# A change to a kernel

A Trainium2 kernel in raw Bass. Each change is traced through the code before it is run; then its result is given, and at the end why.

## The inputs

From the reference program:

~~~python
kernel_name = 'mk_decoder_postln_d2_seqx_r4_3dc8ec'
~~~

The reference program's inputs, by name, type and shape:

~~~text
x: float32 [2, 1024, 256]
ctx_1024: float32 [2, 154, 256]
mask_BxSxS2_bf0: bool [2, 1024, 154]
mask_Bx1xSxS2_ik1: int32 [2, 1, 1024, 154]
L0_attn_w_kv_down: float32 [256, 128]
L0_attn_w_kv_up: float32 [128, 2048]
L0_attn_w_q: float32 [256, 1024]
L0_attn_w_out: float32 [1024, 256]
L0_xattn_Wq: float32 [256, 256]
L0_xattn_bq: float32 [256]
L0_xattn_Wk: float32 [256, 256]
L0_xattn_bk: float32 [256]
L0_xattn_Wv: float32 [256, 256]
L0_xattn_bv: float32 [256]
L0_xattn_Wo: float32 [256, 256]
L0_xattn_bo: float32 [256]
L0_ffn_W1: float32 [1024, 256]
L0_ffn_b1: float32 [1024]
L0_ffn_W2: float32 [256, 1024]
L0_ffn_b2: float32 [256]
L0_ffn_scale: float32 []
L1_attn_Wq: float32 [256, 128]
L1_attn_Wk: float32 [256, 128]
L1_attn_Wg1: float32 [256, 16]
L1_attn_Wg2: float32 [16, 128]
L1_attn_Wv: float32 [256, 256]
L1_attn_Wg: float32 [256, 256]
L1_attn_bg: float32 [256]
L1_attn_Wo: float32 [256, 256]
L1_xattn_Wv: float32 [16, 16]
L1_xattn_Wk: float32 [16, 16]
L1_xattn_Wq: float32 [16, 16]
L1_xattn_Wo: float32 [256, 256]
L1_xattn_bo: float32 [256]
L1_ffn_router_w: float32 [256, 8]
L1_ffn_router_b: float32 [8]
L1_ffn_w1: float32 [8, 256, 512]
L1_ffn_b1: float32 [8, 512]
L1_ffn_w2: float32 [8, 512, 256]
L1_ffn_b2: float32 [8, 256]
~~~

## The kernel

This version passes the check below. Parts that the changes do not touch are left out, as marked.

~~~python
import concourse.bass as bass
# ... lines 2 to 7 stand in the diff
ALU = mybir.AluOpType
ACT = mybir.ActivationFunctionType
AX = mybir.AxisListType.X
P = 128
B, S, D = 2, 1024, 256
CTX = 154
KT = D // P
TILES = B * S // P
SEQ_TILES = S // P
HEADS = 16
EPS = 1e-5
BANK = 512
NEG = -1e30
EXPERTS, TOP = 8, 2
CAPACITY = -(-5 * B * S * TOP // (4 * EXPERTS))
class Links:
    def __init__(self, engine, sem, base=0):
        self.engine, self.sem, self.base, self.n = engine, sem, base, 0
    def after(self, instruction):
        instruction.then_inc(self.sem, 1)
        self.n += 1
        self.engine.wait_ge(self.sem, self.base + self.n)
def wait(engine, sem, n):
    if not isinstance(n, int) or n > 0:
        engine.wait_ge(sem, n)
def rounds(engine, n, body):
    body(0, True, n == 1)
    if n > 2:
        with engine.Fori(1, n - 1) as i:
            body(i, False, False)
    if n > 1:
        body(n - 1, False, True)
class Core:
    def __init__(self, nc, stack):
        self.nc = nc
        self.stack = stack
        def sb(name, shape, dt=F32):
            return stack.enter_context(nc.sbuf_tensor(name, shape, dt))
        self.x = sb("x_tok", [P, TILES, D])
        self.xT = sb("x_chan", [P, KT, B * S])
        self.ctxT = sb("ctx_chan", [P, KT, B, CTX])
        self.ident = sb("ident", [P, P])
        self.ident_bf = sb("ident_bf", [P, P], BF16)
        self.ones_row = sb("ones_row", [1, P])
        self.stats = sb("ln_stats", [P, TILES, 6])
# ... lines 53 to 57 left out
        rows = EXPERTS * CAPACITY
        self.by_expert = nc.dram_tensor("rows_by_expert", (rows + TOP * B * S, D), F32).ap()
        self.y_by_expert = nc.dram_tensor("results_by_expert", (rows, D), F32).ap()
        self.ln_sems = [self.sem("ln_" + n) for n in ("dve_steps", "var_ready", "rstd_ready", "x_ready", "xT_in_psum",
                                                      "xT_copied", "stored")]
        self.zeroed = self.sem("rows_zeroed")
    def sem(self, name):
        return self.stack.enter_context(self.nc.semaphore(name))
def constants_and_loads(core, d):
    nc = core.nc
    with ExitStack() as st:
# ... lines 69 to 72 left out
        def _(sp):
            sp.dma_start(core.xT[:, :, :], d["x_chan"].rearrange("(k p) n -> p k n", p=P)).then_inc(loaded, 16)
# ... lines 75 to 79 left out
            sp.dma_start(core.by_expert[0:rows, :].rearrange("(t p) c -> p t c", p=P),
                         core.zeros[:, :].rearrange("p (o c) -> p o c", o=1).to_broadcast([P, rows // P, D])).then_inc(core.zeroed, 16)
            sp.wait_ge(loaded, 48)
        @block.gpsimd
        def _(pool):
# ... lines 85 to 87 left out
            step.after(nc.gpsimd.memset(core.ident[:, :], 0.0))
            step.after(nc.gpsimd.affine_select(out=core.ident[:, :], in_=core.ident[:, :], compare_op=ALU.not_equal,
                                               fill=1.0, base=0, pattern=[[-1, P]], channel_multiplier=1))
            step.after(nc.gpsimd.tensor_copy(core.ident_bf[:, :], core.ident[:, :]))
            step.after(nc.gpsimd.memset(core.zeros[:, :], 0.0))
def layer_norm(core, nth, out=None):
    nc = core.nc
    RING = 4
    GROUP = 4
    COPIES = TILES // GROUP * KT
    s_dve, var_ready, rstd_ready, x_ready, xT_in_psum, xT_copied, stored = core.ln_sems
    with ExitStack() as st:
        ring = st.enter_context(nc.psum_tensor(f"ln{nth}_xT_psum", [P, RING, BANK], F32))
        block = st.enter_context(nc.Block())
        @block.vector
        def _(dve):
            step = Links(dve, s_dve, nth)
            for t in range(TILES):
                last = nc.vector.bn_aggr(core.mean_var[:, t, :], core.stats[:, t, :])
            step.after(last)
            nc.vector.tensor_scalar(core.var_eps[:, :], core.mean_var[:, :, 1], EPS, None, ALU.add).then_inc(var_ready, 1)
            dve.wait_ge(rstd_ready, nth + 1)
            for t in range(TILES):
                nc.vector.tensor_scalar(core.x[:, t, :], core.x[:, t, :], core.mean_var[:, t, 0:1],
                                        core.rstd[:, t:t + 1], ALU.subtract, ALU.mult).then_inc(x_ready, 1)
        @block.gpsimd
        def _(pool):
            pool.wait_ge(var_ready, nth + 1)
            nc.gpsimd.tensor_tensor(core.rstd[:, :], core.var_eps[:, :], core.minus_half[:, :], ALU.pow).then_inc(rstd_ready, 1)
        if out is not None:
            @block.sync
            def _(sp):
# ... lines 120 to 124 left out
                sp.wait_ge(stored, 16 * (TILES // GROUP))
            return
        @block.tensor
        def _(pe):
            for g in range(TILES // GROUP):
                for k in range(KT):
                    n = g * KT + k
                    if n >= RING:
                        pe.wait_ge(xT_copied, COPIES * nth + n - RING + 1)
                    for i in range(GROUP):
                        pe.wait_ge(x_ready, TILES * nth + GROUP * g + i + 1)
                        last = nc.tensor.transpose(ring[:, n % RING, i * P:(i + 1) * P],
                                                   core.x[:, GROUP * g + i, k * P:(k + 1) * P], core.ident[:, :])
                    last.then_inc(xT_in_psum, 1)
        @block.scalar
        def _(act):
            for g in range(TILES // GROUP):
                for k in range(KT):
                    n = g * KT + k
                    act.wait_ge(xT_in_psum, COPIES * nth + n + 1)
                    nc.scalar.activation(core.xT[:, k, g * BANK:(g + 1) * BANK], ring[:, n % RING, :],
                                         ACT.Copy).then_inc(xT_copied, 1)
def latent_attention(core, d):
    nc = core.nc
# ... lines 149 to 168 stand in the diff
        def sem(n):
            return core.sem("mla_" + n)
        w_down = sb("w_down", [P, KT, RANK])
        w_q = sb("w_q", [P, KT, P])
        w_k = sb("w_k", [P, P])
# ... lines 174 to 423 stand in the diff
    HH = HEADS // 2
    HB = 3
    SB = 3
    REST = CTX - P
    RH = 4
    VW = HH * (DH + 1)
    SCALE = DH ** -0.5
    UNITS = [(b, half) for b in range(B) for half in range(2)]
    NU = len(UNITS)
    CHUNK = BANK // P
    BLOCKS = [(h, None) for h in range(HH)] + [(None, r) for r in range(HH // RH)]
    NCH = -(-len(BLOCKS) // CHUNK)
    def by_dve(c):
        return c == 1
    ACT_CHUNKS = NCH - 1
    with ExitStack() as st:
        def sb(n, shape, dt=F32):
            return st.enter_context(nc.sbuf_tensor(f"{name}_{n}", shape, dt))
        def ps(n, shape):
            return st.enter_context(nc.psum_tensor(f"{name}_{n}", shape, F32))
        def sem(n):
            return core.sem(f"{name}_{n}")
        w = {n: sb("w" + n, [P, KT, D]) for n in "qkvo"}
# ... lines 447 to 452 left out
        v = sb("v_tok", [P, B, 2, HH * (VW + DH + 1)])
# ... lines 454 to 456 left out
        kT = sb("k_chan", [P, KT, B * CTX])
        qT = sb("q_chan", [P, B, KT, P])
        s_max = sb("s_max", [P, HB * SB])
        SLOTS = HB * SB
        p_tok = sb("exps_tok", [P, 2, SLOTS * CTX])
        ctx_rest = sb("ctx_rest", [P, KT, B, RH * REST])
        pT = sb("exps_key", [P, 2, len(BLOCKS), P])
        inv_sum = sb("inv_sum", [P, HEADS])
        y = sb("y_tok", [P, D])
        yT = sb("y_chan", [P, KT, P])
        scores = ps("scores", [P, SB, BANK])
        tpose = ps("tpose", [P, 2, BANK])
        outp = ps("outp", [P, 2, HH, DH + 1])
        q_ps = ps("q_psum", [P, KT, P])
        fin = ps("fin", [P, 2, D])
        w_loaded, mask_loaded, setup = sem("w_loaded"), sem("mask_loaded"), sem("setup")
        wz = sem("w_zero")
        kv_done, kv_copied, kv_heads = sem("kv_done"), sem("kv_copied"), sem("kv_heads")
        q_done, q_copied, qk_done, sub_done, exp_done = sem("q_done"), sem("q_copied"), sem("qk_done"), sem("sub_done"), sem("exp_done")
        t_done, copied_act, copied_dve, pv_done = sem("t_done"), sem("pT_by_act"), sem("pT_by_dve"), sem("pv_done")
        y_done, yT_done, yT_copied, out_done, sum_done, s_dve = (sem("y_done"), sem("yT_done"), sem("yT_copied"),
                                                                 sem("out_done"), sem("sum_done"), sem("dve_steps"))
        mask_ready, bias_added, v_ready = sem("mask_ready"), sem("bias_added"), sem("v_ready")
        block = st.enter_context(nc.Block())
        WD = len(w) if not block_diagonal else 1 + 3 * D // DH
        def copy_chunk(copy, u, c):
            first = c * CHUNK
# ... lines 484 to 488 left out
        def _(sp):
            sp.dma_start(mask_raw[:, :, :], d[name + "_mask"].rearrange("b (t p) c -> p (b t) c", p=P)).then_inc(mask_loaded, 16)
            if block_diagonal:
                sp.wait_ge(wz, 3)
                for n in "kqv":
                    for h in range(HEADS):
                        r = h * DH % P
                        sp.dma_start(w[n][r:r + DH, h * DH // P, h * DH:(h + 1) * DH], d[f"{name}_W{n}"]).then_inc(w_loaded, 16)
# ... lines 497 to 609 left out
            def pv(i, u):
                b, half = UNITS[u]
                wait(pe, copied_act, (i * NU + u + 1) * ACT_CHUNKS)
                wait(pe, copied_dve, i * NU + u + 1)
                if half == 0:
                    wait(pe, y_done, i * B + b)
                for n, (h, r) in enumerate(BLOCKS):
                    rows = P if r is None else RH * REST
                    value = v[:, b, half, h * VW:(h + 1) * VW] if r is None else v_rest[:, b, half, r, :]
                    last = nc.tensor.matmul(outp[:, half, :, :].rearrange("p h c -> p (h c)"), pT[0:rows, u % 2, n, :],
                                            value, start=(n == 0), stop=(n == len(BLOCKS) - 1))
                last.then_inc(pv_done, 1)
            def project(i, b):
                wait(pe, y_done, i * B + b + 1)
                for k in range(KT):
                    last = nc.tensor.transpose(fin[:, 0, k * P:(k + 1) * P], y[:, k * P:(k + 1) * P], core.ident[:, :])
                last.then_inc(yT_done, 1)
                wait(pe, yT_copied, i * B + b + 1)
                wait(pe, sum_done, i * B + b)
                for k in range(KT):
                    last = nc.tensor.matmul(fin[:, 1, :], yT[:, k, :], w["o"][:, k, :], start=(k == 0), stop=(k == KT - 1))
                last.then_inc(out_done, 1)
# ... lines 632 to 683 left out
            def copies(i, u):
                for c in range(NCH):
                    if by_dve(c):
                        continue
                    act.wait_ge(t_done, (i * NU + u) * NCH + c + 1)
                    wait(act, pv_done, i * NU + u - 1)
                    copy_chunk(nc.scalar.copy, u, c).then_inc(copied_act, 1)
# ... lines 691 to 749 left out
            def copies(i, u):
                for c in range(NCH):
                    if by_dve(c):
                        dve.wait_ge(t_done, (i * NU + u) * NCH + c + 1)
                        wait(dve, pv_done, i * NU + u - 1)
                        copy_chunk(nc.vector.tensor_copy, u, c).then_inc(copied_dve, 1)
            def normalise(i, b, step):
                dve.wait_ge(pv_done, i * NU + 2 * b + 2)
                step.after(nc.vector.reciprocal(inv_sum[:, :], by_head[:, :, DH]))
                wait(dve, yT_done, i * B + b)
                nc.vector.tensor_tensor(y[:, :].rearrange("p (h e) -> p h e", h=HEADS), by_head[:, :, 0:DH],
                                        inv_sum[:, :].rearrange("p (h o) -> p h o", o=1).to_broadcast([P, HEADS, DH]),
                                        ALU.mult).then_inc(y_done, 1)
# ... lines 763 to 795 left out
def lora_ffn(core, d):
# ... lines 797 to 799 left out
    LORA, FIRST = 16, 1
    NP = LORA // 4
    BLOCKS = S // BANK
# ... lines 803 to 806 left out
    RING = 4
    with ExitStack() as st:
        def sb(n, shape, dt=F32):
            return st.enter_context(nc.sbuf_tensor("ffn_" + n, shape, dt))
        def sem(n):
            return core.sem("ffn_" + n)
# ... lines 813 to 822 left out
        ring = st.enter_context(nc.psum_tensor("ffn_ring", [P, RING, BANK], F32))
        outp = st.enter_context(nc.psum_tensor("ffn_out", [P, 2, BANK], F32))
        w_loaded, tok_loaded, tok_ready = sem("w_loaded"), sem("tok_loaded"), sem("tok_ready")
        outer_done, w_ready = sem("outer_done"), sem("w_ready")
        up_done, gelu_done, out_done, sum_done = sem("up_done"), sem("gelu_done"), sem("out_done"), sem("sum_done")
# ... lines 828 to 926 left out
def gated_linear_attention(core, d):
    nc = core.nc
    DK = D // 2 // HEADS
    DV = D // HEADS
    GATE_NORM = 16.0
    SCALE = DK ** -0.5
    R = 16
    G = B * S // BANK
    PER = 2
    UNITS = [(e, b) for e in range(PER) for b in range(B)]
    NU = len(UNITS)
    with ExitStack() as st:
        def sb(n, shape, dt=F32):
            return st.enter_context(nc.sbuf_tensor("gla_" + n, shape, dt))
        def sem(n):
            return core.sem("gla_" + n)
        w_q, w_k = sb("w_q", [P, KT, P]), sb("w_k", [P, KT, P])
        w_g1, w_g2 = sb("w_g1", [P, KT, R]), sb("w_g2", [R, P])
        w_v, w_g, w_o = sb("w_v", [P, KT, D]), sb("w_g", [P, KT, D]), sb("w_o", [P, KT, D])
# ... lines 946 to 948 left out
        qT, kT = sb("q_chan", [P, B * S]), sb("k_chan", [P, B * S])
# ... lines 950 to 957 left out
        on = sb("o_norm", [P, TILES, D])
        mu, var, rs = sb("o_mean", [P, TILES * HEADS]), sb("o_var", [P, TILES * HEADS]), sb("o_rstd", [P, TILES * HEADS])
        half = sb("minus_half", [P, TILES * HEADS])
        gT = sb("gated_chan", [P, 2, KT, P])
        ring = st.enter_context(nc.psum_tensor("gla_ring", [P, 4, BANK], F32))
        o_ps = st.enter_context(nc.psum_tensor("gla_o", [P, 2, BANK], F32))
        fin = st.enter_context(nc.psum_tensor("gla_fin", [P, 2, BANK], F32))
        w_loaded, setup, s_dve = sem("w_loaded"), sem("setup"), sem("dve_steps")
        proj_done, proj_copied = sem("proj_done"), sem("proj_copied")
# ... lines 967 to 971 left out
        oT_done, gT_done, out_done, sum_done = sem("oT_done"), sem("gT_done"), sem("out_done"), sem("sum_done")
# ... lines 973 to 1025 left out
            def project(t):
                pe.wait_ge(gT_done, t + 1)
                if t >= 2:
                    pe.wait_ge(sum_done, t - 1)
                for k in range(KT):
                    last = nc.tensor.matmul(fin[:, t % 2, 0:D], gT[:, t % 2, k, :], w_o[:, k, :],
                                            start=(k == 0), stop=(k == KT - 1))
                last.then_inc(out_done, 1)
# ... lines 1034 to 1141 left out
def expert_ffn(core, d):
    nc = core.nc
    E, K, F = EXPERTS, TOP, 512
    CAP = CAPACITY
# ... lines 1146 to 1148 left out
    PER = 2
# ... lines 1150 to 1153 left out
    with ExitStack() as st:
        def sb(n, shape, dt=F32):
            return st.enter_context(nc.sbuf_tensor("moe_" + n, shape, dt))
        def sem(n):
            return core.sem("moe_" + n)
        w_r = sb("w_router", [P, KT, E])
        b_r = sb("b_router", [1, E])
        before = sb("before", [P, P])
# ... lines 1162 to 1183 left out
        route = st.enter_context(nc.psum_tensor("moe_route", [P, BANK], F32))
# ... lines 1185 to 1187 left out
        r_loaded, setup, s_dve, logits_done, shifted, exp_done, chosen_done, rank_done, rows_ready = (
            sem(n) for n in ("r_loaded", "setup", "dve_steps", "logits_done", "shifted", "exp_done", "chosen_done",
                             "rank_done", "rows_ready"))
        x_loaded = [sem(f"x_loaded{m}") for m in range(PER)]
        scattered, w_loaded, tp_done, tp_copied, up_done, gelu_done, dn_done, dn_copied, stored = (
            sem(n) for n in ("scattered", "w_loaded", "tp_done", "tp_copied", "up_done", "gelu_done",
                             "dn_done", "dn_copied", "stored"))
# ... lines 1195 to 1399 left out
        core = Core(nc, stack)
# ... lines 1401 to 1436 left out
~~~

## The check

Each version is built for the chip and then run in the instruction-level simulator with its race detector on. The run must end, and the outputs must be finite and agree with the reference within bounds. A version can fail by a data race, a semaphore race, a deadlock, NaN or inf, wrong values, a read of memory that it has not written, or a refusal by the build. The simulator fills memory that was never written with NaN and refuses most reads of bytes that still belong to an earlier tile.

## Change 1, to the kernel above

~~~diff
--- before.py
+++ after.py
@@ -2,6 +2,7 @@
 from concourse import mybir
 from contextlib import ExitStack
 F32 = mybir.dt.float32
+F32R = mybir.dt.float32r
 BF16 = mybir.dt.bfloat16
 I32 = mybir.dt.int32
 U8 = mybir.dt.uint8
@@ -149,20 +150,54 @@
     DH, RANK = 64, P
     PAIRS = HEADS * DH // P
     SCALE = DH ** -0.5
-    Q_GROUPS = B * S // BANK
-    GROUPS = 3 * Q_GROUPS
+    GROUPS = S // BANK
     UNITS = [(b, t, h) for b in range(B) for t in range(SEQ_TILES) for h in range(2)]
     NU = len(UNITS)
+    HALF = NU // B
     CHUNK = BANK // P
-    CHUNKS = [(u, c) for u, (b, t, h) in enumerate(UNITS) for c in range((t + CHUNK) // CHUNK)]
-    NC = len(CHUNKS)
-    first_chunk = [min(i for i, (v, _) in enumerate(CHUNKS) if v == u) for u in range(NU)] + [NC]
     def blocks(u):
         return UNITS[u][1] + 1
-    def by_dve(i):
-        return i % 3 == 2
-    dve_before = [sum(by_dve(j) for j in range(i)) for i in range(NC + 1)]
-    act_before = [i - dve_before[i] for i in range(NC + 1)]
+    def chunks(u):
+        return -(-blocks(u) // CHUNK)
+    PROJECTIONS = [(what, g) for what in "qkv" for g in range(GROUPS)]
+    def step_uses(u, first, last):
+        before = [("T", u, c) for c in range(chunks(u))]
+        n = (u % HALF - 1) // 2
+        if u % 2 == 1 and n < len(PROJECTIONS) and not (last and u >= HALF):
+            what, g = PROJECTIONS[n]
+            before.append((what, 1 - u // HALF, g))
+        after = []
+        if u % 2 == 1 and not (first and u < 2):
+            after.append(("Y", (u - 2) % NU))
+        if u % 2 == 0 and not (first and u < 4):
+            after.append(("O", (u - 3) % NU))
+        return before, after
+    def by_act(use, n):
+        return use[0] in "qkY" or (use[0] == "T" and n % 3 != 2) or (use[0] == "v" and use[2] == 0)
+    def by_dve(use, n):
+        return use[0] in "qkO" or (use[0] == "T" and n % 3 == 2) or (use[0] == "v" and use[2] == 1)
+    class Variant:
+        def __init__(self, first, last):
+            self.steps = [step_uses(u, first, last) for u in range(NU)]
+            self.uses = [use for step in self.steps for part in step for use in part]
+            if not last and len(self.uses) % 2:
+                self.uses.append(("pad",))
+            self.act = [0]
+            self.dve = [0]
+            t = 0
+            self.number = {}
+            self.readers = {}
+            for n, use in enumerate(self.uses):
+                self.number[use] = n
+                readers = (False, False) if use == ("pad",) else (by_act(use, t), by_dve(use, t))
+                self.readers[use] = readers
+                t += use[0] == "T"
+                self.act.append(self.act[-1] + readers[0])
+                self.dve.append(self.dve[-1] + readers[1])
+    FIRST, MIDDLE, LAST = Variant(True, False), Variant(False, False), Variant(False, True)
+    PRO = [(what, 0, g) for what, g in PROJECTIONS]
+    PRO_ACT = sum(by_act(use, 0) for use in PRO)
+    PRO_DVE = sum(by_dve(use, 0) for use in PRO)
     with ExitStack() as st:
         def sb(n, shape, dt=F32):
             return st.enter_context(nc.sbuf_tensor("mla_" + n, shape, dt))
@@ -174,250 +209,334 @@
         w_v = sb("w_v", [P, P])
         w_out = sb("w_out", [P, PAIRS, D])
         latT = sb("latent_chan", [P, B * S])
-        qT = sb("q_chan", [P, B * S])
-        kT = sb("k_chan", [P, B * S])
+        q_split = sb("q_split", [P, 2, B * S], F32R)
+        k_high = sb("k_high", [P, 2, B * S], F32R)
+        k_low = sb("k_low", [P, 2, B * S], F32R)
         v = sb("v_tok", [P, TILES, 2, DH + 1])
         causal = sb("causal", [P, P], BF16)
         causal32 = sb("causal32", [P, P])
         p_tok = sb("exps_tok", [P, 2, S])
         pT = sb("exps_key", [P, 2, SEQ_TILES, P])
-        y = sb("y_tok", [P, TILES, HEADS * DH])
-        yT = sb("y_chan", [P, 2, PAIRS, P])
+        y = sb("y_tok", [P, TILES, P])
+        yT = sb("y_chan", [P, 2, P])
         neg_max = sb("neg_max", [P, 4])
         row_max = sb("row_max", [P, 4])
         inv_sum = sb("inv_sum", [P, 2])
         scores = st.enter_context(nc.psum_tensor("mla_scores", [P, 4, BANK], F32))
-        tpose = st.enter_context(nc.psum_tensor("mla_tpose", [P, 2, BANK], F32))
+        ring = st.enter_context(nc.psum_tensor("mla_ring", [P, 2, BANK], F32))
         outp = st.enter_context(nc.psum_tensor("mla_outp", [P, 2, BANK], F32))
-        w_loaded, w_used, setup = sem("w_loaded"), sem("w_used"), sem("setup")
-        wd_loaded, lat_done, lat_copied = sem("wd_loaded"), sem("lat_done"), sem("lat_copied")
-        proj_done, proj_act, proj_dve = sem("proj_done"), sem("proj_by_act"), sem("proj_by_dve")
-        qk_done, max_done, exp_done, t_done = sem("qk_done"), sem("max_done"), sem("exp_done"), sem("t_done")
-        copied_act, copied_dve, pv_done, y_done = sem("pT_by_act"), sem("pT_by_dve"), sem("pv_done"), sem("y_done")
-        s_dve = sem("dve_steps")
-        yT_done, yT_copied, out_done, sum_done = sem("yT_done"), sem("yT_copied"), sem("out_done"), sem("sum_done")
+        w_loaded, w_used, setup, s_dve = sem("w_loaded"), sem("w_used"), sem("setup"), sem("dve_steps")
+        wd_loaded, wo_loaded, lat_done, lat_copied = sem("wd_loaded"), sem("wo_loaded"), sem("lat_done"), sem("lat_copied")
+        filled, act_read, dve_read = sem("ring_filled"), sem("ring_read_act"), sem("ring_read_dve")
+        qk_done, max_done, exp_done = sem("qk_done"), sem("max_done"), sem("exp_done")
+        pv_done, y_done, sum_done = sem("pv_done"), sem("y_done"), sem("sum_done")
         block = st.enter_context(nc.Block())
+        class Round:
+            def __init__(self, i, first, last):
+                self.i, self.first, self.last = i, first, last
+                self.v = FIRST if first else LAST if last else MIDDLE
+                m = None if first else i - 1
+                self.uses = len(PRO) if first else len(PRO) + len(FIRST.uses) + m * len(MIDDLE.uses)
+                self.act = PRO_ACT if first else PRO_ACT + FIRST.act[-1] + m * MIDDLE.act[-1]
+                self.dve = PRO_DVE if first else PRO_DVE + FIRST.dve[-1] + m * MIDDLE.dve[-1]
+            def bank(self, use):
+                return (len(PRO) + self.v.number[use]) % 2
+            def pair_of(self, use):
+                early = use in (("O", NU - 3), ("Y", NU - 1), ("O", NU - 1))
+                return self.i - 1 if early else self.i
+            def wait_filled(self, engine, use):
+                engine.wait_ge(filled, self.uses + self.v.number[use] + 1)
+            def wait_free(self, engine, use):
+                n = self.v.number[use] - 1
+                if n >= 0:
+                    engine.wait_ge(act_read, self.act + self.v.act[n])
+                    engine.wait_ge(dve_read, self.dve + self.v.dve[n])
+                else:
+                    engine.wait_ge(act_read, self.act)
+                    engine.wait_ge(dve_read, self.dve)
         @block.sync
         def _(sp):
             sp.dma_start(w_down[:, :, :], d["L0_attn_w_kv_down"].rearrange("(k p) n -> p k n", p=P)).then_inc(wd_loaded, 16)
-            with sp.Fori(0, PAIRS) as i:
-                sp.wait_ge(w_used, i)
-                sp.dma_start(w_q[:, :, :], d["w_q_pairs"][i]).then_inc(w_loaded, 16)
-                sp.dma_start(w_k[:, :], d["w_kv_up_pairs"][i]).then_inc(w_loaded, 16)
-                sp.dma_start(w_v[:, :], d["w_kv_up_pairs"][i + PAIRS]).then_inc(w_loaded, 16)
-            sp.dma_start(w_out[:, :, :], d["L0_attn_w_out"].rearrange("(k p) n -> p k n", p=P)).then_inc(wd_loaded, 16)
+            def weights(j, first, last):
+                if not first:
+                    sp.wait_ge(w_used, j * B)
+                sp.dma_start(w_q[:, :, :], d["w_q_pairs"][j]).then_inc(w_loaded, 16)
+                sp.dma_start(w_k[:, :], d["w_kv_up_pairs"][j]).then_inc(w_loaded, 16)
+                sp.dma_start(w_v[:, :], d["w_kv_up_pairs"][j + PAIRS]).then_inc(w_loaded, 16)
+                if first:
+                    sp.dma_start(w_out[:, :, :], d["L0_attn_w_out"].rearrange("(k p) n -> p k n", p=P)).then_inc(wo_loaded, 16)
+            rounds(sp, PAIRS, weights)
         @block.gpsimd
         def _(pool):
-            nc.gpsimd.memset(v[:, :, :, DH:DH + 1], 1.0).then_inc(setup, 1)
-            nc.gpsimd.memset(causal32[:, :], 0.0).then_inc(setup, 1)
-            pool.wait_ge(setup, 2)
-            nc.gpsimd.affine_select(out=causal32[:, :], in_=causal32[:, :], compare_op=ALU.is_ge, fill=NEG,
-                                    base=0, pattern=[[-1, P]], channel_multiplier=1).then_inc(setup, 1)
-            pool.wait_ge(setup, 3)
-            nc.gpsimd.tensor_copy(causal[:, :], causal32[:, :]).then_inc(setup, 1)
+            step = Links(pool, setup)
+            step.after(nc.gpsimd.memset(v[:, :, :, DH:DH + 1], 1.0))
+            step.after(nc.gpsimd.memset(causal32[:, :], 0.0))
+            step.after(nc.gpsimd.affine_select(out=causal32[:, :], in_=causal32[:, :], compare_op=ALU.is_ge, fill=NEG,
+                                               base=0, pattern=[[-1, P]], channel_multiplier=1))
+            step.after(nc.gpsimd.tensor_copy(causal[:, :], causal32[:, :]))
+            step.after(nc.gpsimd.memset(k_low[DH:P, 0, :].bitcast(F32), 0.0))
+            step.after(nc.gpsimd.memset(k_low[0:DH, 1, :].bitcast(F32), 0.0))
         @block.tensor
         def _(pe):
             pe.wait_ge(wd_loaded, 16)
-            for g in range(Q_GROUPS):
+            for g in range(B * GROUPS):
                 for k in range(KT):
                     last = nc.tensor.matmul(scores[:, g, :], w_down[:, k, :], core.xT[:, k, g * BANK:(g + 1) * BANK],
                                             start=(k == 0), stop=(k == KT - 1))
                 last.then_inc(lat_done, 1)
-            pe.wait_ge(lat_copied, Q_GROUPS)
-            pe.wait_ge(setup, 4)
-            with pe.Fori(0, PAIRS) as i:
-                pe.wait_ge(w_loaded, 48 * i + 48)
-                pe.wait_ge(exp_done, NU * i)
-                pe.wait_ge(y_done, NU * i)
-                for g in range(GROUPS):
-                    if g >= 4:
-                        pe.wait_ge(proj_act, 6 * i + (g - 4) // 2 + 1) if g % 2 == 0 else \
-                            pe.wait_ge(proj_dve, 6 * i + (g - 4) // 2 + 1)
-                    n = g % Q_GROUPS
-                    if g < Q_GROUPS:
-                        for k in range(KT):
-                            last = nc.tensor.matmul(scores[:, g % 4, :], w_q[:, k, :],
-                                                    core.xT[:, k, n * BANK:(n + 1) * BANK],
-                                                    start=(k == 0), stop=(k == KT - 1))
-                    elif g < 2 * Q_GROUPS:
-                        last = nc.tensor.matmul(scores[:, g % 4, :], w_k[:, :], latT[:, n * BANK:(n + 1) * BANK],
+            pe.wait_ge(lat_copied, B * GROUPS)
+            pe.wait_ge(setup, 6)
+            def projection(use, bank):
+                what, b, g = use
+                n = b * GROUPS + g
+                if what == "q":
+                    for k in range(KT):
+                        last = nc.tensor.matmul(ring[:, bank, :], w_q[:, k, :], core.xT[:, k, n * BANK:(n + 1) * BANK],
+                                                start=(k == 0), stop=(k == KT - 1))
+                elif what == "k":
+                    last = nc.tensor.matmul(ring[:, bank, :], w_k[:, :], latT[:, n * BANK:(n + 1) * BANK],
+                                            start=True, stop=True)
+                else:
+                    for j in range(CHUNK):
+                        last = nc.tensor.matmul(ring[:, bank, j * P:(j + 1) * P],
+                                                latT[:, (CHUNK * n + j) * P:(CHUNK * n + j + 1) * P], w_v[:, :],
                                                 start=True, stop=True)
-                    else:
-                        for j in range(4):
-                            last = nc.tensor.matmul(scores[:, g % 4, j * P:(j + 1) * P],
-                                                    latT[:, (4 * n + j) * P:(4 * n + j + 1) * P], w_v[:, :],
-                                                    start=True, stop=True)
-                    last.then_inc(proj_done, 1)
-                last_proj = nc.tensor.matmul(outp[:, 0, 0:P], core.ident_bf[:, :], causal[:, :], start=True, stop=True)
-                last_proj.then_inc(w_used, 1)
-                pe.wait_ge(proj_act, 6 * i + 6)
-                pe.wait_ge(proj_dve, 6 * i + 6)
-                def qk(u):
-                    b, t, h = UNITS[u]
-                    if u >= 2:
-                        pe.wait_ge(exp_done, NU * i + u - 1)
-                    rows = slice(h * DH, (h + 1) * DH)
-                    width = (t + 1) * P
-                    for c in range(0, width, BANK):
-                        n = min(BANK, width - c)
-                        bank = 2 * (u % 2) + c // BANK
-                        diagonal = c + n == width
-                        last = nc.tensor.matmul(scores[:, bank, 0:n], qT[rows, b * S + t * P:b * S + (t + 1) * P],
-                                                kT[rows, b * S + c:b * S + c + n], start=True, stop=not diagonal)
-                        if diagonal:
-                            last = nc.tensor.matmul(scores[:, bank, n - P:n], core.ident_bf[:, :], causal[:, :],
-                                                    start=False, stop=True)
-                    last.then_inc(qk_done, 1)
-                def transposes(u):
-                    pe.wait_ge(exp_done, NU * i + u + 1)
-                    for c in range(first_chunk[u], first_chunk[u + 1]):
-                        if c >= 2:
-                            pe.wait_ge(copied_dve, dve_before[NC] * i + dve_before[c - 1]) if by_dve(c - 2) else \
-                                pe.wait_ge(copied_act, act_before[NC] * i + act_before[c - 1])
-                        part = CHUNKS[c][1]
-                        for j in range(min(CHUNK, blocks(u) - part * CHUNK)):
-                            at = (part * CHUNK + j) * P
-                            last = nc.tensor.transpose(tpose[:, c % 2, j * P:(j + 1) * P],
-                                                       p_tok[:, u % 2, at:at + P], core.ident[:, :])
-                        last.then_inc(t_done, 1)
-                def pv(u):
-                    b, t, h = UNITS[u]
-                    pe.wait_ge(copied_act, act_before[NC] * i + act_before[first_chunk[u + 1]])
-                    pe.wait_ge(copied_dve, dve_before[NC] * i + dve_before[first_chunk[u + 1]])
-                    if u >= 2:
-                        pe.wait_ge(y_done, NU * i + u - 1)
-                    for j in range(blocks(u)):
-                        last = nc.tensor.matmul(outp[:, u % 2, 0:DH + 1], pT[:, u % 2, j, :],
-                                                v[:, b * SEQ_TILES + j, h, :], start=(j == 0), stop=(j == blocks(u) - 1))
-                    last.then_inc(pv_done, 1)
-                qk(0)
+                last.then_inc(filled, 1)
+            def qk(r, i, u):
+                b, t, h = UNITS[u]
+                wait(pe, exp_done, i * NU + u - 1)
+                width = (t + 1) * P
+                for c in range(0, width, BANK):
+                    n = min(BANK, width - c)
+                    bank = 2 * (u % 2) + c // BANK
+                    diagonal = c + n == width
+                    lhs = q_split[:, h, b * S + t * P:b * S + (t + 1) * P]
+                    nc.tensor.matmul(scores[:, bank, 0:n], lhs, k_high[:, h, b * S + c:b * S + c + n], start=True, stop=False)
+                    last = nc.tensor.matmul(scores[:, bank, 0:n], lhs, k_low[:, h, b * S + c:b * S + c + n],
+                                            start=False, stop=not diagonal)
+                    if diagonal:
+                        last = nc.tensor.matmul(scores[:, bank, n - P:n], core.ident_bf[:, :], causal[:, :],
+                                                start=False, stop=True)
+                last.then_inc(qk_done, 1)
+            def transposes(r, use):
+                _, u, c = use
+                if c == 0:
+                    pe.wait_ge(exp_done, r.i * NU + u + 1)
+                for j in range(min(CHUNK, blocks(u) - c * CHUNK)):
+                    at = (c * CHUNK + j) * P
+                    last = nc.tensor.transpose(ring[:, r.bank(use), j * P:(j + 1) * P], p_tok[:, u % 2, at:at + P], core.ident[:, :])
+                last.then_inc(filled, 1)
+            def pv(r, i, u):
+                b, t, h = UNITS[u]
+                wait(pe, y_done, i * NU + u - 1)
+                for j in range(blocks(u)):
+                    last = nc.tensor.matmul(outp[:, u % 2, 0:2 * (DH + 1)], pT[:, u % 2, j, :],
+                                            v[:, b * SEQ_TILES + j, :, :].rearrange("p h c -> p (h c)"),
+                                            start=(j == 0), stop=(j == blocks(u) - 1))
+                last.then_inc(pv_done, 1)
+            def tile_work(r, use, bank, pair):
+                u = use[1]
+                b, t, _ = UNITS[u]
+                if use[0] == "Y":
+                    pe.wait_ge(y_done, pair * NU + u + 1)
+                    last = nc.tensor.transpose(ring[:, bank, 0:P], y[:, b * SEQ_TILES + t, :], core.ident[:, :])
+                else:
+                    last = nc.tensor.matmul(ring[:, bank, 0:D], yT[:, (u // 2) % 2, :], w_out[:, pair, :], start=True, stop=True)
+                last.then_inc(filled, 1)
+            pe.wait_ge(w_loaded, 48)
+            for n, use in enumerate(PRO):
+                if n >= 2:
+                    pe.wait_ge(act_read, sum(by_act(x, 0) for x in PRO[:n - 1]))
+                    wait(pe, dve_read, sum(by_dve(x, 0) for x in PRO[:n - 1]))
+                projection(use, n % 2)
+            pe.sem_inc(w_used, 1)
+            pe.wait_ge(act_read, PRO_ACT)
+            pe.wait_ge(dve_read, PRO_DVE)
+            pe.wait_ge(wo_loaded, 16)
+            def one_round(i, first, last):
+                r = Round(i, first, last)
+                if first:
+                    qk(r, i, 0)
                 for u in range(NU):
+                    if u == HALF - 1 or (u == NU - 1 and not last):
+                        n = max(r.v.number[use] for use in r.v.uses if use[0] in "qkv" and use[1] == 1 - u // HALF) + 1
+                        pe.wait_ge(act_read, r.act + r.v.act[n])
+                        pe.wait_ge(dve_read, r.dve + r.v.dve[n])
                     if u + 1 < NU:
-                        qk(u + 1)
-                    transposes(u)
-                    if u >= 1:
-                        pv(u - 1)
-                pv(NU - 1)
-            pe.wait_ge(wd_loaded, 32)
-            pe.wait_ge(y_done, NU * PAIRS)
-            def project(t):
-                pe.wait_ge(yT_copied, 2 * t + 2)
-                if t >= 2:
-                    pe.wait_ge(sum_done, t - 1)
-                for k in range(PAIRS):
-                    last = nc.tensor.matmul(outp[:, t % 2, 0:D], yT[:, t % 2, k, :], w_out[:, k, :],
-                                            start=(k == 0), stop=(k == PAIRS - 1))
-                last.then_inc(out_done, 1)
-            for t in range(TILES):
-                for half in range(2):
-                    n = 2 * t + half
-                    if n >= 4:
-                        pe.wait_ge(yT_copied, n - 3)
-                    for j in range(4):
-                        k = 4 * half + j
-                        last = nc.tensor.transpose(scores[:, n % 4, j * P:(j + 1) * P], y[:, t, k * P:(k + 1) * P],
-                                                   core.ident[:, :])
-                    last.then_inc(yT_done, 1)
-                if t >= 1:
-                    project(t - 1)
-            project(TILES - 1)
+                        qk(r, i, u + 1)
+                    elif not last:
+                        qk(r, i + 1, 0)
+                    before, after = r.v.steps[u]
+                    for use in before:
+                        r.wait_free(pe, use)
+                        if use[0] == "T":
+                            transposes(r, use)
+                        else:
+                            if use == ("q", 0, 0):
+                                pe.wait_ge(w_loaded, 48 * i + 96)
+                            projection(use, r.bank(use))
+                            if use[0::2] == PROJECTIONS[-1]:
+                                pe.sem_inc(w_used, 1)
+                    if u > 0 or not first:
+                        if u > 0:
+                            n = r.v.number[("T", u - 1, chunks(u - 1) - 1)] + 1
+                            pe.wait_ge(act_read, r.act + r.v.act[n])
+                            pe.wait_ge(dve_read, r.dve + r.v.dve[n])
+                            pv(r, i, u - 1)
+                        else:
+                            pe.wait_ge(act_read, r.act)
+                            pe.wait_ge(dve_read, r.dve)
+                            pv(r, i - 1, NU - 1)
+                    for use in after:
+                        r.wait_free(pe, use)
+                        if use[0] == "O":
+                            y_use = ("Y", use[1])
+                            if y_use in r.v.number and r.v.number[y_use] < r.v.number[use]:
+                                pe.wait_ge(act_read, r.act + r.v.act[r.v.number[y_use] + 1])
+                            else:
+                                pe.wait_ge(act_read, r.act)
+                        tile_work(r, use, r.bank(use), r.pair_of(use))
+                if not last and r.v.uses[-1] == ("pad",):
+                    pe.sem_inc(filled, 1)
+                if last:
+                    pe.wait_ge(act_read, r.act + r.v.act[-1])
+                    pe.wait_ge(dve_read, r.dve + r.v.dve[-1])
+                    tile_work(r, ("O", NU - 3), 0, i)
+                    pv(r, i, NU - 1)
+                    tile_work(r, ("Y", NU - 1), 1, i)
+                    pe.wait_ge(act_read, r.act + r.v.act[-1] + 1)
+                    pe.wait_ge(dve_read, r.dve + r.v.dve[-1] + 1)
+                    tile_work(r, ("O", NU - 1), 0, i)
+            rounds(pe, PAIRS, one_round)
+        HEAD = [slice(0, DH), slice(DH, P)]
         @block.scalar
         def _(act):
-            for g in range(Q_GROUPS):
+            for g in range(B * GROUPS):
                 act.wait_ge(lat_done, g + 1)
                 nc.scalar.activation(latT[:, g * BANK:(g + 1) * BANK], scores[:, g, :], ACT.Copy).then_inc(lat_copied, 1)
-            with act.Fori(0, PAIRS) as i:
-                for g in range(0, GROUPS, 2):
-                    act.wait_ge(proj_done, GROUPS * i + g + 1)
-                    n = g % Q_GROUPS
-                    if g < 2 * Q_GROUPS:
-                        dst = (qT if g < Q_GROUPS else kT)[:, n * BANK:(n + 1) * BANK]
-                        nc.scalar.activation(dst, scores[:, g % 4, :], ACT.Copy).then_inc(proj_act, 1)
-                    else:
-                        nc.scalar.activation(v[:, 4 * n:4 * n + 4, :, 0:DH],
-                                             scores[:, g % 4, :].rearrange("p (t h e) -> p t h e", t=4, h=2),
-                                             ACT.Copy).then_inc(proj_act, 1)
-                def copies(u):
-                    for c in range(first_chunk[u], first_chunk[u + 1]):
-                        if by_dve(c):
-                            continue
-                        act.wait_ge(t_done, NC * i + c + 1)
-                        if u >= 2:
-                            act.wait_ge(pv_done, NU * i + u - 1)
-                        part = CHUNKS[c][1]
-                        n = min(CHUNK, blocks(u) - part * CHUNK)
-                        nc.scalar.activation(pT[:, u % 2, part * CHUNK:part * CHUNK + n, :].rearrange("p j q -> p (j q)"),
-                                             tpose[:, c % 2, 0:n * P], ACT.Copy).then_inc(copied_act, 1)
+            def read(use, bank):
+                src = ring[:, bank, :]
+                if use[0] == "T":
+                    _, u, c = use
+                    n = min(CHUNK, blocks(u) - c * CHUNK)
+                    last = nc.scalar.copy(pT[:, u % 2, c * CHUNK:c * CHUNK + n, :].rearrange("p j q -> p (j q)"), src[:, 0:n * P])
+                elif use[0] in "qk":
+                    what, b, g = use
+                    cols = slice((b * GROUPS + g) * BANK, (b * GROUPS + g + 1) * BANK)
+                    dst = q_split if what == "q" else k_high
+                    if what == "k":
+                        nc.scalar.copy(dst[HEAD[1], 0, cols], src[HEAD[0], :])
+                    for h in range(2):
+                        last = nc.scalar.copy(dst[HEAD[h], h, cols], src[HEAD[h], :])
+                elif use[0] == "v":
+                    n = (use[1] * GROUPS + use[2]) * CHUNK
+                    last = nc.scalar.activation(v[:, n:n + CHUNK, :, 0:DH],
+                                                src.rearrange("p (t h e) -> p t h e", t=CHUNK, h=2), ACT.Copy)
+                else:
+                    last = nc.scalar.copy(yT[:, (use[1] // 2) % 2, :], src[:, 0:P])
+                last.then_inc(act_read, 1)
+            act.wait_ge(setup, 6)
+            for n, use in enumerate(PRO):
+                if by_act(use, 0):
+                    act.wait_ge(filled, n + 1)
+                    read(use, n % 2)
+            def one_round(i, first, last):
+                r = Round(i, first, last)
                 for u in range(NU):
-                    act.wait_ge(max_done, NU * i + u + 1)
-                    if u >= 2:
-                        act.wait_ge(t_done, NC * i + first_chunk[u - 1])
+                    act.wait_ge(max_done, i * NU + u + 1)
                     nc.scalar.activation(p_tok[:, u % 2, 0:blocks(u) * P],
                                          scores[:, 2 * (u % 2):2 * (u % 2) + 2, :].rearrange("p c n -> p (c n)")[:, 0:blocks(u) * P],
                                          ACT.Exp, bias=neg_max[:, u % 4:u % 4 + 1], scale=SCALE).then_inc(exp_done, 1)
-                    if u >= 1:
-                        copies(u - 1)
-                copies(NU - 1)
-            for n in range(2 * TILES):
-                t, half = n // 2, n % 2
-                act.wait_ge(yT_done, n + 1)
-                if t >= 2:
-                    act.wait_ge(out_done, t - 1)
-                nc.scalar.activation(yT[:, t % 2, 4 * half:4 * half + 4, :].rearrange("p k q -> p (k q)"),
-                                     scores[:, n % 4, :], ACT.Copy).then_inc(yT_copied, 1)
+                    for part in r.v.steps[u]:
+                        for use in part:
+                            if r.v.readers[use][0]:
+                                r.wait_filled(act, use)
+                                read(use, r.bank(use))
+                if last:
+                    act.wait_ge(filled, r.uses + len(r.v.uses) + 2)
+                    read(("Y", NU - 1), 1)
+            rounds(act, PAIRS, one_round)
         @block.vector
         def _(dve):
-            with dve.Fori(0, PAIRS) as i:
-                step = Links(dve, s_dve, i * (2 * NU))
-                for g in range(1, GROUPS, 2):
-                    dve.wait_ge(proj_done, GROUPS * i + g + 1)
-                    n = g % Q_GROUPS
-                    if g < 2 * Q_GROUPS:
-                        dst = (qT if g < Q_GROUPS else kT)[:, n * BANK:(n + 1) * BANK]
-                        nc.vector.tensor_copy(dst, scores[:, g % 4, :]).then_inc(proj_dve, 1)
-                    else:
-                        nc.vector.tensor_copy(v[:, 4 * n:4 * n + 4, :, 0:DH],
-                                              scores[:, g % 4, :].rearrange("p (t h e) -> p t h e", t=4, h=2)).then_inc(proj_dve, 1)
-                def copies(u):
-                    for c in range(first_chunk[u], first_chunk[u + 1]):
-                        if not by_dve(c):
-                            continue
-                        dve.wait_ge(t_done, NC * i + c + 1)
-                        if u >= 2:
-                            dve.wait_ge(pv_done, NU * i + u - 1)
-                        part = CHUNKS[c][1]
-                        n = min(CHUNK, blocks(u) - part * CHUNK)
-                        nc.vector.tensor_copy(pT[:, u % 2, part * CHUNK:part * CHUNK + n, :].rearrange("p j q -> p (j q)"),
-                                              tpose[:, c % 2, 0:n * P]).then_inc(copied_dve, 1)
-                def normalise(u):
-                    b, t, h = UNITS[u]
-                    dve.wait_ge(pv_done, NU * i + u + 1)
-                    step.after(nc.vector.reciprocal(inv_sum[:, u % 2:u % 2 + 1], outp[:, u % 2, DH:DH + 1]))
-                    nc.vector.tensor_scalar(y[:, b * SEQ_TILES + t, bass.ds(i * P + h * DH, DH)], outp[:, u % 2, 0:DH],
-                                            inv_sum[:, u % 2:u % 2 + 1], None, ALU.mult).then_inc(y_done, 1)
+            def read(use, bank, pair, count, final=False):
+                src = ring[:, bank, :]
+                if use[0] == "T":
+                    _, u, c = use
+                    n = min(CHUNK, blocks(u) - c * CHUNK)
+                    last = nc.vector.tensor_copy(pT[:, u % 2, c * CHUNK:c * CHUNK + n, :].rearrange("p j q -> p (j q)"), src[:, 0:n * P])
+                elif use[0] in "qk":
+                    what, b, g = use
+                    cols = slice((b * GROUPS + g) * BANK, (b * GROUPS + g + 1) * BANK)
+                    dve.wait_ge(act_read, count)
+                    high = q_split if what == "q" else k_high
+                    low = q_split if what == "q" else k_low
+                    if what == "k":
+                        nc.vector.tensor_copy(k_high[HEAD[0], 1, cols], src[HEAD[1], :])
+                    for h in range(2):
+                        rows = HEAD[1 - h] if what == "q" else HEAD[h]
+                        last = nc.vector.tensor_tensor(low[rows, h, cols], src[HEAD[h], :], high[HEAD[h], h, cols].bitcast(F32),
+                                                       ALU.subtract)
+                elif use[0] == "v":
+                    n = (use[1] * GROUPS + use[2]) * CHUNK
+                    last = nc.vector.tensor_copy(v[:, n:n + CHUNK, :, 0:DH], src.rearrange("p (t h e) -> p t h e", t=CHUNK, h=2))
+                else:
+                    b, t, _ = UNITS[use[1]]
+                    tile = b * SEQ_TILES + t
+                    last = nc.vector.tensor_tensor(core.x[:, tile, :], src[:, 0:D], core.x[:, tile, :], ALU.add)
+                last.then_inc(dve_read, 1)
+                if final:
+                    dve.wait_ge(dve_read, final)
+                    nc.vector.bn_stats(core.stats[:, tile, :], core.x[:, tile, :])
+            def maximum(i, u, step):
+                dve.wait_ge(qk_done, i * NU + u + 1)
+                step.after(nc.vector.tensor_reduce(
+                    row_max[:, u % 4:u % 4 + 1],
+                    scores[:, 2 * (u % 2):2 * (u % 2) + 2, :].rearrange("p c n -> p (c n)")[:, 0:blocks(u) * P], AX, ALU.max))
+                nc.vector.tensor_scalar(neg_max[:, u % 4:u % 4 + 1], row_max[:, u % 4:u % 4 + 1], -SCALE, None,
+                                        ALU.mult).then_inc(max_done, 1)
+            def normalise(i, u, step):
+                b, t, h = UNITS[u]
+                dve.wait_ge(pv_done, i * NU + u + 1)
+                at = h * (DH + 1)
+                step.after(nc.vector.reciprocal(inv_sum[:, u % 2:u % 2 + 1], outp[:, u % 2, at + DH:at + DH + 1]))
+                nc.vector.tensor_scalar(y[:, b * SEQ_TILES + t, h * DH:(h + 1) * DH], outp[:, u % 2, at:at + DH],
+                                        inv_sum[:, u % 2:u % 2 + 1], None, ALU.mult).then_inc(y_done, 1)
+            for n, use in enumerate(PRO):
+                if by_dve(use, 0):
+                    dve.wait_ge(filled, n + 1)
+                    read(use, n % 2, 0, sum(by_act(x, 0) for x in PRO[:n + 1]))
+            def one_round(i, first, last):
+                r = Round(i, first, last)
+                step = Links(dve, s_dve, 0 if first else 2 * NU * i)
+                if first:
+                    maximum(i, 0, step)
                 for u in range(NU):
-                    dve.wait_ge(qk_done, NU * i + u + 1)
-                    step.after(nc.vector.tensor_reduce(
-                        row_max[:, u % 4:u % 4 + 1],
-                        scores[:, 2 * (u % 2):2 * (u % 2) + 2, :].rearrange("p c n -> p (c n)")[:, 0:blocks(u) * P],
-                        AX, ALU.max))
-                    if u >= 4:
-                        dve.wait_ge(exp_done, NU * i + u - 3)
-                    nc.vector.tensor_scalar(neg_max[:, u % 4:u % 4 + 1], row_max[:, u % 4:u % 4 + 1], -SCALE, None,
-                                            ALU.mult).then_inc(max_done, 1)
-                    if u >= 1:
-                        copies(u - 1)
-                    if u >= 2:
-                        normalise(u - 2)
-                copies(NU - 1)
-                normalise(NU - 2)
-                normalise(NU - 1)
-            step = Links(dve, s_dve, PAIRS * 2 * NU)
-            for t in range(TILES):
-                dve.wait_ge(out_done, t + 1)
-                nc.vector.tensor_tensor(core.x[:, t, :], outp[:, t % 2, 0:D], core.x[:, t, :], ALU.add).then_inc(sum_done, 1)
-                dve.wait_ge(sum_done, t + 1)
-                nc.vector.bn_stats(core.stats[:, t, :], core.x[:, t, :])
+                    if u + 1 < NU:
+                        maximum(i, u + 1, step)
+                    elif not last:
+                        maximum(i + 1, 0, step)
+                    for part, uses in enumerate(r.v.steps[u]):
+                        if part == 1:
+                            if u > 0:
+                                normalise(i, u - 1, step)
+                            elif not first:
+                                normalise(i - 1, NU - 1, step)
+                        for use in uses:
+                            if r.v.readers[use][1]:
+                                r.wait_filled(dve, use)
+                                pair = r.pair_of(use)
+                                final = last and use[0] == "O" and pair is i
+                                n = r.v.number[use] + 1
+                                read(use, r.bank(use), pair, r.act + r.v.act[n], r.dve + r.v.dve[n] if final else False)
+                if last:
+                    n = r.uses + len(r.v.uses)
+                    done = r.dve + r.v.dve[-1]
+                    dve.wait_ge(filled, n + 1)
+                    read(("O", NU - 3), 0, i, None, done + 1)
+                    normalise(i, NU - 1, step)
+                    dve.wait_ge(filled, n + 3)
+                    read(("O", NU - 1), 0, i, None, done + 2)
+            rounds(dve, PAIRS, one_round)
 def cross_attention(core, d, name, block_diagonal, mask_value):
     nc = core.nc
     DH = D // HEADS
~~~

### Trace

1. Hunks in order.
- `F32R` is added.
- The MLA plan becomes `step_uses`, `Variant` and `PRO`, which number the uses of one ring.
- Buffers: `q_split`, `k_high`, `k_low` (F32R) replace `qT`, `kT`; `y` and `yT` shrink; `ring` replaces `tpose`; the semaphores `filled`, `act_read`, `dve_read` and `wo_loaded` appear.
- SP loads weights through `rounds`.
- Pool adds two memsets of `k_low`.
- PE interleaves qk, transposes, projections, pv, Y and O.
- ACT and DVE read the ring by use. DVE adds each pair's output into `core.x`.

2. Space. PSUM holds 4 + 2 + 2 = 8 banks. In SBUF the q/k tiles grow from 16 to 48 KiB per partition, `y` falls from 64 to 8 KiB and `yT` from 8 to 1 KiB. The total shrinks.

3. Ring numbering. NU=32, HALF=16. T uses: 4·1+4·2=12 per head and batch, 48 in all. Projections: 12, or 6 in LAST. FIRST has 48+12+15+14=89 and is padded to 90. MIDDLE has 48+12+16+16=92, LAST 48+6+16+16=86. PRO has 6. Every round therefore starts at an even number, and `(len(PRO) + number) % 2` agrees between engines. `wait_free` uses `act[number-1]`, the reads of all uses through number-2, which is the last user of the same bank. Number 0 waits for the whole previous round. Reuse is covered.

4. Round bases: for i=7, m=6, and the MIDDLE rounds are 1..6. `Fori(1, n-1)` runs exactly those.

5. Do ACT and DVE meet in one ring bank? Both read q and k. DVE executes `dve.wait_ge(act_read, count)` first, with count including this use's ACT read, so even the `k_high[HEAD[0], 1, cols]` copy follows ACT. In PRO the counts are 1, 2, 3, 4. The bank is ordered.

6. Operands and arithmetic. `q_split[:, h]` holds high q in HEAD[h] and low q in the other half. `k_high[:, h]` has the high part in both halves: ACT writes (rows 1, h 0), (0,0), (1,1), and DVE writes (0,1). `k_low` has the remainder in HEAD[h] and Pool zeros in the other half, and PE waits `setup` 6. The sum is (qh+ql)·kh + qh·kl. Only ql·kl is lost, which is tiny. Each subtraction has one PSUM and one SBUF input, both starting at partition 64h. Start partitions are 0 or 64. Moving widths are at most 512.

7. Projection hazards. Batch 1 is projected at u=1,3,..,11, and batch 0 of the next pair at 17..27. The old batch 1's last qk is issued at the previous round's u=30, and pv(31) at u=0, both before u=1. Old batch 0 ends with qk(15) and with pv(15) at u=16. The Trainium skill's TensorE page states that matmuls complete in program order, so a `filled` count implies the older reads ended. New data is awaited at u=15 and u=31 before the next qk, on both `act_read` and `dve_read`.

8. Removed `t_done` wait before Exp: can exp(u) overwrite `p_tok[u % 2]` too soon? Exp needs max(u), which needs `qk_done` u. qk(u) is issued after transposes(u-2), so PE order closes it. The removed `pv_done` wait on pT is closed likewise: T(u) is issued after pv(u-2). For `neg_max`, qk(u) waited exp(u-2), which is past exp(u-4).

9. y and yT. Y(u-2) at odd u waits `y_done` pair·NU+(u-2)+1. At u=1 it takes Y(31) of pair i-1, normalised by DVE at u=0. O(1) at u=4 reads yT slot 0, written from Y(1) at u=3, and awaits that number on `act_read`. O(29) at u=0 awaits `r.act`. O(31) at u=2 finds Y(31) earlier in the same round. Slot 0 is rewritten by Y(5) at u=7, after O(1) in PE order. `pair_of` gives i-1 for exactly the carried uses.

10. Semaphore bases of `s_dve`. FIRST: 33 maxima + 31 normalisations = 64. MIDDLE: 32+32. The base is 64i, which matches. `outp`: pv waits for y of u-2, whose multiply was the bank's last reader.

11. Waits in a circle? At iteration u, PE issues qk(u+1), which needs exp(u-1). DVE takes max(u+1), then T reads, then normalise(u-1) after pv(u-1). ACT takes exp(u), then its reads. pv(u-1) needs the T(u-1) reads and the y of u-3, both from earlier iterations. The projection at u=11 needs chunk reads of T(11), and DVE reaches those after qk(12), already issued. No cycle appears.

12. Tail. After 86 uses PE waits for every read, then issues O(29) bank 0, pv(31), Y(31) bank 1, then O(31) after one more read by each. ACT waits n+2; DVE waits n+1 and n+3. These fit. `final` is r.dve+v.dve[n] for regular O uses and done+1, done+2 in the tail, so `bn_stats` follows its own add. `pair is i` holds for the plain int 7 and fails for carried uses.

13. Weights. SP waits `w_used` 2j. PE gives 1 in PRO, then one after each ("v", b, 1), so j=1 is released at u=11 of round 0 and j=7 at round 6, count 14. `w_loaded` at ("q",0,0) is 48i+96, at i=6 384 = 8·48. The counts fit.

14. But what kind of increment is it? `pe.sem_inc(w_used, 1)` stands apart from the four v matmuls that read `w_v`. The Trainium skill's PSUM page warns that an increment on a trailing nop may fire when earlier engine work is merely dispatched. If `sem_inc` is such an instruction, the DMA into `w_v` at u=11 is a race. Likewise the pad `pe.sem_inc(filled, 1)` follows Y(29) (number 88), and ACT's wait for 6+89=95 could be met by it. The printed lines do not show whether `sem_inc` waits for the engine, and the Trainium skill does not say how that call is lowered. This stays open as the one real risk.

15. Weighing. Every bank, slot and count closes, the tail included. The riskiest new access is the DMA over `w_v` after `pe.sem_inc(w_used, 1)`. `sp.wait_ge(w_used, j * B)` closes it if the increment follows PE's queue; if not, the data race there comes first, ahead of the pad's semaphore race. The rest of the scheme is consistent, so a pass is forecast with limited confidence.

Verdict before the run: it passes the check (chance of passing: 57 in 100).

### Result

The version failed with a data race.

~~~text
RaceCondition: Single-core race (core 0)
WRITE(mla_w_v) without proper synchronization with prior op READ(mla_w_v) which is PE instruction #165, but this WRITE is only synchronized with PE instructions through #159. The current op is SDMA packets on HWDGE queue of SP (qSPDynamicHW) engines 0,1,2,3,4,5,6,7,8,9,10,11,12,13,14,15 (#11 on engine 0).
Prior Instruction I-441 :  PE Matmult out=[dt.float32@mla_ring_set+896:[[1024, 128], [1, 128]]] in=[dt.float32@mla_w_v_set:[[128, 128], [1, 128]], dt.float32@mla_latent_chan_set+1920:[[2048, 128], [1, 128]]] start_tensor_calc=True stop_tensor_calc=True tile_size=(128, 128) tile_position=(0, 0)  update:S[mla_ring_filled]++1
Current Instruction I-117 :  SP DMACopy out=[dt.float32@mla_w_v_set:[[128, 128], [1, 128]], R64[SP_bcreg0_lo:SP_bcreg0_hi]] in=[dt.float32@in_w_kv_up_pairs_set:R[SP_tmp_115][[128, 128], [1, 128]], R64[SP_bcreg0_lo:SP_bcreg0_hi]] queue=qSPDynamicHW mode=Copy oob_is_err=True cce_op=AluOpType.bypass single_packet=False ant_dge_precooked=True  update:S[mla_w_loaded]+=16
~~~

## Trying a fix

Step 14 found this fault. PE #165, column 896, is the last matmul of `("v", 1, 1)`; the DMA (SP #11) knows PE only through #159, because `pe.sem_inc(w_used, 1)` does not await it. Each increment, the pad's too, needs a wait for completed work before it.

~~~diff
--- before.py
+++ after.py
@@ -350,4 +350,5 @@
                     wait(pe, dve_read, sum(by_dve(x, 0) for x in PRO[:n - 1]))
                 projection(use, n % 2)
+            pe.wait_ge(filled, len(PRO))
             pe.sem_inc(w_used, 1)
             pe.wait_ge(act_read, PRO_ACT)
@@ -377,4 +378,5 @@
                             projection(use, r.bank(use))
                             if use[0::2] == PROJECTIONS[-1]:
+                                r.wait_filled(pe, use)
                                 pe.sem_inc(w_used, 1)
                     if u > 0 or not first:
@@ -398,4 +400,5 @@
                         tile_work(r, use, r.bank(use), r.pair_of(use))
                 if not last and r.v.uses[-1] == ("pad",):
+                    pe.wait_ge(filled, r.uses + r.v.number[("pad",)])
                     pe.sem_inc(filled, 1)
                 if last:
~~~

Each `w_used` increment now follows a wait on the `filled` count of the last matmul that read the weights. The pad waits for 6 + 89 = 95, so it cannot stand in for Y(29). All counted increments come from matmuls already issued, so no circle arises, and no total changes. Recounting rings, buffers and tail shows no second fault; the remaining risk is whether the detector carries the order through `sem_inc`, and numerical or race faults later in the rounds. Chance of passing: 85 in 100.

The patched version passed the check.

The pass confirms that PE's waits on `filled` order the refill after the reads. The patch cures the race. "Each increment" is too wide: PRO's wait is surplus, since SP first waits for 2. "(SP #11)" is wrong: #11 counts packets on DMA engine 0. "All counted increments come from matmuls" leaves out the pad's own, which the waits of later rounds count too; PE issued it earlier, so no circle arises all the same. No run tested the pad's wait alone, so it is unproven, and the patched version was not run on a chip.

## Why change 1 failed

The PSUM page that step 14 cites decides it: a sequencer instruction's increment can fire once earlier work is merely dispatched, so a completion signal belongs on the producing instruction, on a later matmul queued behind it or on a drain, or else behind a wait for the completed work. Before the change a matmul queued behind the projections raised `w_used` itself, and matmuls complete in program order. On a chip the DMA could overwrite weights still being read; its latency may often hide this (not run), but nothing orders it.

The trace in hindsight. Step 14 reached the very place, then left it open: "The printed lines do not show whether `sem_inc` waits for the engine". Step 15 turned that into a forecast of a pass, although it had made closure depend on "if the increment follows PE's queue".

The printed code offered two signs. The removed version raised `w_used` from a matmul, `last_proj.then_inc(w_used, 1)`, and every `filled` increment that stands for PE work hangs on `last`. The new bare increments on PE (two of `w_used`, one of `filled`) have no instruction to complete. Step 14 is also wrong that the page leaves the kind of increment open: it names semaphore operations, beside the nop, among the instructions that the sequencer itself executes. Step 13 checked only the counts of `w_used`, which are right (2 at u=11 of round 0, 14 in round 6), not what each increment proves.

Recounted, the use totals 89, 92 and 86, the `s_dve` totals and the yT slots stand. The second suspicion, that the pad could meet the wait for 95 before Y(29) is done, follows from the same rule, but no run reported it. The patched version puts a wait for 95 before the pad's increment, which closes that path too.

To carry over. When a change signals finished engine work by a bare `sem_inc` instead of `then_inc` on the instruction that does the work, ask which completed instruction the increment proves. A correct count does not order the DMA that refills the weights after the matmuls that read them.
